# A change to a kernel

A Trainium2 kernel in raw Bass. Each change is traced through the code before it is run; then its result is given, and at the end why.

## The inputs

From the reference program:

~~~python
kernel_name = 'mk_adj_preln_d2_adj_r2_9d97a6'
_drawn_inputs = setup_inputs
def setup_inputs(seed: int=0):
    np.random.seed(seed)
    _w = jnp.asarray
    def _rec_inputs():
        import jax
        import jax.numpy as jnp
        _gk = jax.random.key(seed)
        x = -0.0002928 + 1 * jax.random.normal(jax.random.fold_in(_gk, 1), (8192, 128), jnp.float32)
        _a = jax.random.bernoulli(jax.random.fold_in(_gk, 2), 0.00195312, (8192, 8192))
        _a = jnp.logical_or(_a, jnp.swapaxes(_a, -1, -2))
        _a = jnp.logical_or(_a, jnp.eye(8192, dtype=bool))
        adj = _a.astype(jnp.int32)
        return (x, adj)
    x, adj = _rec_inputs()
    def _L0_gnn_setup():
        import jax, jax.numpy as jnp
        import numpy as np
        N = 8192
        D = 128
        key = jax.random.key(seed)
        k1, k2, k3, k4 = jax.random.split(key, 4)
        x = jax.random.normal(k1, (N, D), dtype=jnp.float32)
        adj = jax.random.randint(k2, (N, N), 0, 2, dtype=jnp.int32)
        W = jax.random.normal(k3, (D, D), dtype=jnp.float32) * 0.05
        b = jax.random.normal(k4, (D,), dtype=jnp.float32) * 0.05
        return {'x': x, 'adj': adj, 'W': W, 'b': b}
    _L0_gnn_all = _L0_gnn_setup()
    _L0_gnn_in = {k: v for k, v in _L0_gnn_all.items() if k in ('W', 'b')}
    del _L0_gnn_all
    def _L1_gnn_setup():
        import jax, jax.numpy as jnp
        import numpy as np
        N = 4096
        F_IN = 128
        F_OUT = 128
        ALPHA = 0.2
        NEG_BIG = -9000000000000000.0
        key = jax.random.key(seed)
        k1, k2, k3, k4 = jax.random.split(key, 4)
        h = jax.random.normal(k1, (N, F_IN), dtype=jnp.float32)
        adj = jax.random.randint(k2, (N, N), 0, 2, dtype=jnp.int32)
        W = jax.random.normal(k3, (F_IN, F_OUT), dtype=jnp.float32) * (1.414 / np.sqrt(F_IN))
        a = jax.random.normal(k4, (2 * F_OUT, 1), dtype=jnp.float32) * (1.414 / np.sqrt(2 * F_OUT))
        return {'h': h, 'adj': adj, 'W': W, 'a': a}
    _L1_gnn_all = _L1_gnn_setup()
    _L1_gnn_in = {k: v for k, v in _L1_gnn_all.items() if k in ('W', 'a')}
    del _L1_gnn_all
    return {'x': x, 'adj': adj, 'L0_gnn_W': _L0_gnn_in['W'], 'L0_gnn_b': _L0_gnn_in['b'], 'L1_gnn_W': _L1_gnn_in['W'], 'L1_gnn_a': _L1_gnn_in['a']}
def setup_inputs(seed=0):
    import zlib
    import numpy as np
    out = dict(_drawn_inputs(seed))
    spreads = {}
    factors = {}
    for name, (base, spread) in spreads.items():
        noise = np.random.default_rng([zlib.crc32(name.encode()), seed]).standard_normal(out[name].shape)
        drawn = base * np.exp(spread * noise) if base else spread * noise
        out[name] = jnp.asarray(drawn.astype(out[name].dtype))
    for name, factor in factors.items():
        out[name] = (out[name] * factor).astype(out[name].dtype)
    return out
~~~

## The kernel

This version passes the check below. Parts that the changes do not touch are left out, as marked.

~~~python
from contextlib import ExitStack
import concourse.bass as bass
from concourse import mybir
P = 128
LEAK = 0.2
LN_EPS = 1e-5
LIFT = 36.0
LO_SCALE = 2048.0
GATE = 64.0
ALU = mybir.AluOpType
ACT = mybir.ActivationFunctionType
F32 = mybir.dt.float32
# ... lines 13 to 16 left out
def two_layer_gnn(nc, x, adj, w0t, b0, w1, a, out):
    D = x.shape[2]
    BLOCKS = adj.shape[0]
    CHUNKS = adj.shape[1]
    TJ = adj.shape[3]
    BLK = adj.shape[4]
    JT = CHUNKS * TJ
    QUARTERS = 4
    QC = CHUNKS // QUARTERS
    ADJ_RING = 5
    EQ_RING = 2 * QC
    GT_RING = 2 * QC
    SEG = 4
    HW = 2 * D + 1
    YW = D + 1
    NQ = BLOCKS * QUARTERS
    assert TJ * P == BLK and BLOCKS * TJ == JT and QC == 4 and BLOCKS == CHUNKS
    strips, segments, segment_at = [], [], {}
# ... lines 35 to 43 left out
        first = s + 1 if s < BLOCKS - 1 else 0
        for lo in range(first, BLOCKS, SEG):
            add_segment(lo, min(lo + SEG, BLOCKS), ("upper", s))
        strips.append((s, first, BLOCKS))
    LOWER = BLOCKS - 1
    strip_last_segment = {m: z for z, (m, _, _) in enumerate(segments)}
    units_before, n = [], 0
    for _, lo, hi in segments:
# ... lines 52 to 55 left out
    def strip_of_upper(s):
        return LOWER + BLOCKS - 1 - s
# ... lines 58 to 62 left out
    with ctx:
# ... lines 64 to 67 left out
        def sem(name):
            return ctx.enter_context(nc.semaphore(name))
# ... lines 70 to 72 left out
        eq = sb("eq", [P, EQ_RING, TJ, BLK], BF16)
# ... lines 74 to 76 left out
        strip_mask = sb("strip_mask", [P, SEG, TJ, BLK], U8)
        prob = sb("prob", [P, TJ, BLK], F32)
        r_row = sb("r_row", [P, 2, BLK], F32)
        strip_sum = sb("strip_sum", [P, 2, TJ, YW], F32)
        low_in = sb("low_in", [P, 2, TJ, YW], F32)
        xb = sb("xb", [P, TJ, D], F32)
        x1 = sb("x1", [P, 2, TJ, D], F32)
        agg_raw = low_in[:].rearrange("p r t f -> p (r t f)")[:, 0:TJ * HW].rearrange("p (t f) -> p t f", t=TJ)
        agg = sb("agg", [P, TJ, D], F32)
        feat_t = sb("feat_t", [P, TJ, P], F32)
        stats = sb("stats", [P, JT, 6], F32)
        mean_var = sb("mean_var", [P, JT, 2], F32)
        rstd = sb("rstd", [P, JT], F32)
        rdeg = sb("rdeg", [P, TJ], F32)
        g_col = sb("g_col", [P, JT], F32)
        v_col = sb("v_col", [P, TJ], F32)
        fin_rec = sb("fin_rec", [P, TJ], F32)
        ident = sb("ident", [P, P], F32)
        w0t_s = sb("w0t_s", [P, D], F32)
        w1_s = sb("w1_s", [P, D], F32)
        b_s = sb("b_s", [P, D], F32)
        a_s = sb("a_s", [P, 2, D], F32)
        wa = sb("wa", [P, 2], F32)
        wa_rep = sb("wa_rep", [P, 2, P], F32)
# ... lines 101 to 103 left out
        g_bias, f_bias, r_bias = cst[:, 0:1], cst[:, 1:2], cst[:, 2:3]
        gate_bias, eps = cst[:, 3:4], cst[:, 4:5]
        neg = feat_t
        pos = agg
        junk = agg
        bank = 512
        agg_ps = ps("agg_ps", [P, TJ, bank])
        strip_ps = ps("strip_ps", [P, 2, bank])
        turn_ps = ps("turn_ps", [P, bank])
        proj_ps = ps("proj_ps", [P, bank])
        def strip_out(i):
            return strip_ps[:, i // 2, (i % 2) * YW:(i % 2 + 1) * YW]
# ... lines 116 to 121 left out
        rows_stored = [sem(f"rows_stored{r}") for r in range(2)]
        sums_stored = [sem(f"sums_stored{r}") for r in range(2)]
        r_loaded = [sem(f"r_loaded{r}") for r in range(2)]
        rest_loaded = [sem(f"rest_loaded{r}") for r in range(2)]
        out_stored = sem("out_stored")
        ident_zero = sem("ident_zero")
        ident_made = sem("ident_made")
# ... lines 129 to 131 left out
        ln_std = sem("ln_std")
        ln_low = sem("ln_low")
        h_made = sem("h_made")
        wa_made = sem("wa_made")
        norm_made = sem("norm_made")
# ... lines 137 to 142 stand in the diff
        bits_made = sem("bits_made")
        masks_made = sem("masks_made")
        eq_used = sem("eq_used")
        agg_taken = sem("agg_taken")
        agg_made = sem("agg_made")
        turn_done = sem("turn_done")
        turn_taken = sem("turn_taken")
        proj_done = sem("proj_done")
        x1_made = sem("x1_made")
        dev_ready = sem("dev_ready")
        std_made = sem("std_made")
        h1_made = sem("h1_made")
        v_made = sem("v_made")
        gf_made = sem("gf_made")
        u_made = sem("u_made")
        y_made = sem("y_made")
        r_made = sem("r_made")
# ... lines 160 to 165 stand in the diff
        block = ctx.enter_context(nc.Block())
        @block.sync
        def _(sp):
            def load_adj(g):
                if g >= ADJ_RING:
                    sp.wait_ge(eq_made, g - ADJ_RING + 1)
                    sp.wait_ge(gt_made, g - ADJ_RING + 1)
                sp.dma_start(adj_in[:, g % ADJ_RING], adj[g // CHUNKS, g % CHUNKS])\
                  .then_inc(adj_loaded[g % ADJ_RING], 16)
            def store_bits(Q):
                t, q = divmod(Q, QUARTERS)
                sp.wait_ge(bits_made, Q + 1)
                sp.dma_start(gt_dram[t, :, q * QC:(q + 1) * QC, :], bits_out[:, Q % 2])\
                  .then_inc(bits_stored[Q % 2], 16)
            def load_bits(z):
                m, lo, hi = segments[z]
# ... lines 182 to 200 left out
            def load_r(s):
                if s > BLOCKS - 3:
                    return
                for r in range(2):
                    sp.wait_ge(rows_stored[r], 32 * BLOCKS // 2)
                sp.wait_ge(prob_made, units_upto_strip[strip_of_upper(s + 2)])
                sp.dma_start(r_row[:, s % 2, :], r_dram[s]).then_inc(r_loaded[s % 2], 16)
            def load_rest(s):
                if s <= BLOCKS - 3:
                    sp.wait_ge(out_made, BLOCKS - 2 - s)
                    sp.dma_start(x1[:, s % 2], x1_dram[s]).then_inc(rest_loaded[s % 2], 16)
                if s < BLOCKS - 1:
                    for r in range(2):
                        sp.wait_ge(sums_stored[r], 16 * ((LOWER + 1 - r) // 2))
                    sp.dma_start(low_in[:, s % 2], low_dram[s]).then_inc(rest_loaded[s % 2], 16)
# ... lines 216 to 233 stand in the diff
                    if q == 0 and t >= 2:
                        store_rows(t - 2)
                    if q == 1 and t >= 3:
                        store_sums(t - 3)
            for s in range(BLOCKS - 1, -1, -1):
                load_r(s)
                for z in segment_at.get(("upper", s), []):
                    load_bits(z)
                if s == BLOCKS - 1:
                    store_rows(BLOCKS - 1)
                    store_sums(LOWER - 1)
# ... lines 245 to 251 left out
        def _(pool):
            nc.gpsimd.memset(ident[:], 0.0).then_inc(ident_zero, 1)
            nc.gpsimd.memset(ones[:], 1.0).then_inc(ident_zero, 1)
            nc.gpsimd.memset(h[:, :, 2 * D:HW], 1.0).then_inc(ident_zero, 1)
# ... lines 256 to 259 left out
            nc.gpsimd.affine_select(out=ident[:], in_=ident[:], compare_op=ALU.not_equal, fill=1.0, base=0,
                                    pattern=[[-1, P]], channel_multiplier=1).then_inc(ident_made, 1)
            pool.wait_ge(const_loaded, 16 * 5)
            for t in range(BLOCKS):
                pool.wait_ge(xblk_loaded, 16 * (t + 1))
# ... lines 265 to 270 stand in the diff
                n = JT // QUARTERS
                act.dma_start(y[:, q * n:(q + 1) * n, 0:D],
                              x[q * n:(q + 1) * n].rearrange("t p d -> p t d")).then_inc(x_loaded[q], 16)
            act.dma_start(w1_s[:], w1).then_inc(const_loaded, 16)
            act.dma_start(w0t_s[:], w0t).then_inc(const_loaded, 16)
            act.dma_start(b_s[:], b0.partition_broadcast(P)).then_inc(const_loaded, 16)
# ... lines 277 to 284 stand in the diff
                    nc.scalar.activation(gt[:, g % GT_RING], adj_in[:, g % ADJ_RING], ACT.Sigmoid,
                                         bias=gate_bias, scale=GATE).then_inc(gt_made, 1)
            def split_h(q):
                n = JT // QUARTERS
                j = slice(q * n, (q + 1) * n)
                act.wait_ge(ln_stat, q + 1)
                nc.scalar.activation(rstd[:, j], mean_var[:, j, 1], ACT.Sqrt, bias=eps).then_inc(ln_std, 1)
                act.wait_ge(ln_low, q + 1)
                nc.scalar.activation(h[:, j, D:2 * D], y[:, j, 0:D], ACT.Copy, scale=LO_SCALE).then_inc(h_made, 1)
            def take_strip(m):
                act.wait_ge(prob_used, units_upto_strip[m])
                if 2 <= m < LOWER + 2:
                    act.wait_ge(sums_stored[m % 2], 16 * (m // 2))
                if m >= LOWER + 2:
                    act.wait_ge(out_made, m - LOWER - 1)
                for b in range(2):
                    last = nc.scalar.activation(strip_sum[:, m % 2, 2 * b:2 * b + 2, :],
                                                strip_ps[:, b, 0:2 * YW].rearrange("p (t f) -> p t f", t=2),
                                                ACT.Copy)
                last.then_inc(strip_taken, 1)
            def take_turn(n):
                t, second = divmod(n, 2)
                act.wait_ge(turn_done, 3 * t + second + 1)
                if second == 0 and t >= 1:
                    act.wait_ge(turn_done, 3 * t)
                if second == 1:
# ... lines 311 to 361 stand in the diff
                    act.wait_ge(neg_made, BLOCKS - 1 - s)
                    nc.scalar.activation(neg[:], neg[:], ACT.Exp).then_inc(exp_made, 1)
                take_strip(strip_of_upper(s))
            act.wait_ge(neg_made, BLOCKS)
            nc.scalar.activation(neg[:], neg[:], ACT.Exp).then_inc(exp_made, 1)
        @block.vector
        def _(dve):
            links = [0]
            def link(instruction):
                links[0] += 1
                instruction.then_inc(dve_step, 1)
                dve.wait_ge(dve_step, links[0])
            def layer_norm_x(q):
                n = JT // QUARTERS
                js = slice(q * n, (q + 1) * n)
                dve.wait_ge(x_loaded[q], 16)
                for j in range(q * n, (q + 1) * n):
                    last = nc.vector.bn_stats(stats[:, j, :], y[:, j, 0:D])
                link(last)
                for j in range(q * n, (q + 1) * n):
                    last = nc.vector.bn_aggr(mean_var[:, j, :], stats[:, j, :])
                last.then_inc(ln_stat, 1)
                dve.wait_ge(ln_stat, q + 1)
                dve.wait_ge(ln_std, q + 1)
                link(nc.vector.reciprocal(rstd[:, js], rstd[:, js]))
                for j in range(q * n, (q + 1) * n):
                    last = nc.vector.tensor_scalar(y[:, j, 0:D], y[:, j, 0:D], mean_var[:, j, 0:1],
                                                   rstd[:, j:j + 1], ALU.subtract, ALU.mult)
                link(last)
                link(nc.vector.tensor_scalar(h[:, js, 0:D], y[:, js, 0:D], 0.0, None, ALU.max))
# ... lines 392 to 399 stand in the diff
                    nc.vector.tensor_scalar(eq[:, g % EQ_RING], adj_in[:, g % ADJ_RING], 1.0, None,
                                            ALU.is_equal).then_inc(eq_made, 1)
            def pack(Q):
                dve.wait_ge(gt_made, QC * (Q + 1))
                if Q >= 2:
                    dve.wait_ge(bits_stored[Q % 2], 16 * (Q // 2))
                half = slice((Q % 2) * QC, (Q % 2 + 1) * QC)
                g4 = gt[:, half].rearrange("p c (h k) f -> p (c h) k f", k=2).bitcast(I32)
                nc.vector.scalar_tensor_tensor(out=g4[:, :, 0, :], in0=g4[:, :, 0, :], scalar=1, in1=g4[:, :, 1, :],
                                               op0=ALU.logical_shift_left,
                                               op1=ALU.bitwise_or).then_inc(pairs_made, 1)
                dve.wait_ge(pairs_made, Q + 1)
                g2 = gt[:, half].bitcast(I32)
# ... lines 413 to 419 stand in the diff
                    if m < LOWER or s == BLOCKS - 1:
                        dve.wait_ge(r_made, s + 1)
                    if m > LOWER and s <= BLOCKS - 3:
                        dve.wait_ge(r_loaded[s % 2], 16 * ((BLOCKS - 1 - s) // 2))
                dve.wait_ge(bits_loaded[z % 2], 16 * (z // 2 + 1))
                if z >= 1:
                    dve.wait_ge(prob_made, units_before[z])
                for k in range(TJ):
                    last = nc.vector.tensor_scalar(
                        strip_mask[:, 0:hi - lo, k, :].bitcast(I32), bits_in[:, z % 2, 0:hi - lo, :].bitcast(I32),
# ... lines 430 to 450 stand in the diff
                    dve.wait_ge(turn_done, 3 * e - 1)
                nc.vector.reciprocal(rdeg[:], agg_raw[:, :, 2 * D])
                nc.vector.scalar_tensor_tensor(out=agg[:], in0=agg_raw[:, :, D:2 * D], scalar=1.0 / LO_SCALE,
                                               in1=agg_raw[:, :, 0:D], op0=ALU.mult,
                                               op1=ALU.add).then_inc(agg_made, 1)
            def residual_norm(e):
                dve.wait_ge(agg_made, e + 1)
                dve.wait_ge(proj_done, 2 * e + 1)
                dve.wait_ge(xb_made, e + 1)
                if e >= 2:
                    dve.wait_ge(rows_stored[e % 2], 32 * (e // 2))
                for i in range(TJ):
                    last = nc.vector.scalar_tensor_tensor(out=x1[:, e % 2, i, :], in0=proj_ps[:, i * D:(i + 1) * D],
                                                          scalar=rdeg[:, i:i + 1], in1=xb[:, i, :],
                                                          op0=ALU.mult, op1=ALU.add)
                last.then_inc(x1_made, 1)
                dve.wait_ge(x1_made, e + 1)
                for i in range(TJ):
                    last = nc.vector.bn_stats(stats[:, i, :], x1[:, e % 2, i, :])
                link(last)
# ... lines 471 to 476 stand in the diff
                for i in range(TJ):
                    last = nc.vector.tensor_scalar(agg[:, i, :], x1[:, e % 2, i, :], mean_var[:, i, 0:1],
                                                   rstd[:, i:i + 1], ALU.subtract, ALU.mult)
                link(last)
                nc.vector.tensor_scalar(agg[:], agg[:], 0.0, None, ALU.max).then_inc(h1_made, 1)
            def logits(e):
                dve.wait_ge(proj_done, 2 * e + 2)
                if e >= 1:
                    dve.wait_ge(gf_made, e)
                for i in range(TJ):
                    last = nc.vector.tensor_tensor_reduce(junk[:, i, :], proj_ps[:, i * D:(i + 1) * D], a_s[:, 1, :],
                                                          1.0, 0.0, ALU.mult, ALU.add, v_col[:, i:i + 1])
                last.then_inc(v_made, 1)
                dve.wait_ge(turn_done, 3 * e + 3)
                if e >= 2:
# ... lines 492 to 538 stand in the diff
                        nc.vector.tensor_scalar(cst[:, 0:1], vmax[:], LEAK - 1.0, LIFT, ALU.mult,
# ... lines 540 to 616 stand in the diff
                if second:
                    pe.wait_ge(turn_taken, 2 * e + 1)
                elif e >= 1:
                    pe.wait_ge(u_made, e)
                else:
                    pe.wait_ge(norm_taken, 1)
                for i in range(TJ):
                    mm = nc.tensor.transpose(turn_ps[:, i * P:(i + 1) * P], agg[:, i, :], ident[:])
                mm.then_inc(turn_done, 1)
            def project(n):
                e, second = divmod(n, 2)
                pe.wait_ge(turn_taken, n + 1)
                if second:
                    pe.wait_ge(x1_made, e + 1)
                elif e >= 1:
                    pe.wait_ge(y_made, e)
                for i in range(TJ):
                    mm = nc.tensor.matmul(proj_ps[:, i * D:(i + 1) * D], feat_t[:, i, :],
                                          (w1_s if second else w0t_s)[:], start=True, stop=True)
                mm.then_inc(proj_done, 1)
            pe.wait_ge(ident_made, 1)
# ... lines 638 to 654 stand in the diff
                        nc.tensor.matmul(turn_ps[:, 0:1], wa_rep[:, 1, :], wa[:, 1:2],
# ... lines 656 to 662 stand in the diff
    from concourse.bass_utils import run_bass_kernel_spmd
    n, d = x.shape
    blocks, tj, p = 16, 4, 128
    chunks = n // (tj * p)
    blk = n // blocks
    a5 = np.ascontiguousarray(adj.reshape(blocks, blk, chunks, tj, p).transpose(0, 2, 4, 3, 1))
# ... lines 669 to 682 left out
~~~

## The check

Each version is built for the chip and then run in the instruction-level simulator with its race detector on. The run must end, and the outputs must be finite and agree with the reference within bounds. A version can fail by a data race, a semaphore race, a deadlock, NaN or inf, wrong values, a read of memory that it has not written, or a refusal by the build. The simulator fills memory that was never written with NaN and refuses most reads of bytes that still belong to an earlier tile.

## Change 1, to the kernel above

~~~diff
--- before.py
+++ after.py
@@ -137,6 +137,7 @@
         norm_taken = sem("norm_taken")
         vmax_made = sem("vmax_made")
         dve_step = sem("dve_step")
+        pool_step = sem("pool_step")
         eq_made = sem("eq_made")
         gt_made = sem("gt_made")
         pairs_made = sem("pairs_made")
@@ -160,6 +161,8 @@
         prob_made = sem("prob_made")
         prob_used = sem("prob_used")
         strip_taken = sem("strip_taken")
+        total_made = sem("total_made")
+        rec_made = sem("rec_made")
         neg_made = sem("neg_made")
         exp_made = sem("exp_made")
         out_made = sem("out_made")
@@ -216,18 +219,17 @@
             def store_out(s):
                 sp.wait_ge(out_made, BLOCKS - s)
                 sp.dma_start(out[s * TJ:(s + 1) * TJ].rearrange("t p d -> p t d"), pos[:]).then_inc(out_stored, 16)
-            for g in range(ADJ_RING):
+            for g in range(ADJ_RING + QC):
                 load_adj(g)
             for t in range(BLOCKS + 1):
                 for q in range(QUARTERS):
                     Q = t * QUARTERS + q
+                    for g in range((Q + 1) * QC + ADJ_RING, (Q + 2) * QC + ADJ_RING):
+                        if g < BLOCKS * CHUNKS:
+                            load_adj(g)
                     if t < BLOCKS:
-                        for g in range(Q * QC, (Q + 1) * QC):
-                            if g + ADJ_RING < BLOCKS * CHUNKS:
-                                load_adj(g + ADJ_RING)
                         store_bits(Q)
-                    nt, nq = divmod(Q + 1, QUARTERS)
-                    for z in segment_at.get((nt, nq), []):
+                    for z in segment_at.get(divmod(Q + 1, QUARTERS), []):
                         load_bits(z)
                     if q == 3 and t < BLOCKS:
                         load_x_block(t)
@@ -265,6 +267,40 @@
                 for i in range(TJ):
                     last = nc.gpsimd.tensor_tensor(xb[:, i, :], xb[:, i, :], b_s[:], ALU.add)
                 last.then_inc(xb_made, 1)
+            links = [0]
+            def link(instruction):
+                links[0] += 1
+                instruction.then_inc(pool_step, 1)
+                pool.wait_ge(pool_step, links[0])
+            for s in range(BLOCKS - 1, -1, -1):
+                m = strip_of_upper(s)
+                slot = s % 2
+                pool.wait_ge(strip_taken, m + 1)
+                if s == BLOCKS - 1:
+                    pool.wait_ge(x1_made, BLOCKS)
+                else:
+                    pool.wait_ge(rest_loaded[slot],
+                                 32 * ((BLOCKS - 1 - s) // 2) + (16 if s % 2 == BLOCKS % 2 else 0))
+                total = strip_sum[:, m % 2]
+                if s < BLOCKS - 1:
+                    nc.gpsimd.tensor_tensor(total, total, low_in[:, slot], ALU.add).then_inc(total_made, 1)
+                else:
+                    nc.gpsimd.memset(ident[:, 0:1], 0.0).then_inc(total_made, 1)
+                link(nc.gpsimd.tensor_scalar(x1[:, slot], x1[:, slot], -1.0, None, ALU.add))
+                pool.wait_ge(rec_made, BLOCKS - s)
+                for i in range(TJ):
+                    last = nc.gpsimd.tensor_scalar(neg[:, i, :], total[:, i, 0:D], fin_rec[:, i:i + 1], 0.0,
+                                                   ALU.mult, ALU.min)
+                last.then_inc(neg_made, 1)
+                if s < BLOCKS - 1:
+                    pool.wait_ge(out_stored, 16 * (BLOCKS - 1 - s))
+                for i in range(TJ):
+                    last = nc.gpsimd.tensor_scalar(pos[:, i, :], total[:, i, 0:D], fin_rec[:, i:i + 1], 0.0,
+                                                   ALU.mult, ALU.max)
+                link(last)
+                link(nc.gpsimd.tensor_tensor(pos[:], pos[:], x1[:, slot], ALU.add))
+                pool.wait_ge(exp_made, BLOCKS - s)
+                nc.gpsimd.tensor_tensor(pos[:], pos[:], neg[:], ALU.add).then_inc(out_made, 1)
         @block.scalar
         def _(act):
             for q in range(QUARTERS):
@@ -277,8 +313,9 @@
             act.dma_start(a_s[:, 0, :], a[0].partition_broadcast(P)).then_inc(const_loaded, 16)
             act.dma_start(a_s[:, 1, :], a[1].partition_broadcast(P)).then_inc(const_loaded, 16)
             act.wait_ge(ident_made, 1)
-            def gates(Q):
-                for g in range(Q * QC, (Q + 1) * QC):
+            def gate(Q, p):
+                g = Q * QC + p
+                if Q < NQ:
                     act.wait_ge(adj_loaded[g % ADJ_RING], 16 * (g // ADJ_RING + 1))
                     if Q >= 2:
                         act.wait_ge(bits_made, Q - 1)
@@ -311,51 +348,58 @@
                     act.wait_ge(proj_done, 2 * t + 1)
                 nc.scalar.activation(feat_t[:].rearrange("p t f -> p (t f)"), turn_ps[:],
                                      ACT.Copy).then_inc(turn_taken, 1)
+            def take_sums(t):
+                act.wait_ge(eq_used, CHUNKS * (t + 1))
+                if t >= 1:
+                    act.wait_ge(agg_made, t)
+                nc.scalar.activation(agg_raw, agg_ps[:, :, 0:HW], ACT.Copy).then_inc(agg_taken, 1)
+            def std(e):
+                act.wait_ge(dev_ready, e + 1)
+                nc.scalar.activation(rstd[:, 0:TJ], mean_var[:, 0:TJ, 1], ACT.Sqrt, bias=eps).then_inc(std_made, 1)
+            def factors(e):
+                if e == 0:
+                    act.wait_ge(vmax_made, 2)
+                js = slice(e * TJ, (e + 1) * TJ)
+                act.wait_ge(v_made, e + 1)
+                nc.scalar.activation(g_col[:, js], v_col[:], ACT.Exp, bias=g_bias, scale=1.0 - LEAK)
+                nc.scalar.activation(y[:, js, D], v_col[:], ACT.Exp, bias=f_bias, scale=LEAK).then_inc(gf_made, 1)
+                act.wait_ge(u_made, e + 1)
+                nc.scalar.activation(r_row[:, e % 2, :], r_row[:, e % 2, :], ACT.Exp, bias=r_bias,
+                                     scale=LEAK - 1.0).then_inc(r_made, 1)
+                act.wait_ge(gf_made, e + 1)
+                for i in range(TJ):
+                    last = nc.scalar.activation(y[:, e * TJ + i, 0:D], proj_ps[:, i * D:(i + 1) * D],
+                                                ACT.Copy, scale=y[:, e * TJ + i, D:YW])
+                last.then_inc(y_made, 1)
             split_h(0)
-            gates(0)
+            for p in range(QC):
+                gate(0, p)
             for t in range(BLOCKS + 1):
                 e = t - 1
                 for q in range(QUARTERS):
+                    Q = t * QUARTERS + q
+                    if q == 0 and e >= 0:
+                        take_sums(e)
+                    if q == 0 and t >= 3:
+                        take_strip(t - 3)
+                    gate(Q + 1, 0)
                     if t == 0 and q + 1 < QUARTERS:
                         split_h(q + 1)
-                    if t * QUARTERS + q + 1 < NQ:
-                        gates(t * QUARTERS + q + 1)
-                    if q == 0:
-                        if 0 <= t - 3:
-                            take_strip(t - 3)
-                        if e >= 0:
-                            take_turn(2 * e)
+                    if q == 1 and e >= 0:
+                        take_turn(2 * e)
+                    if q == 3 and e >= 0:
+                        take_turn(2 * e + 1)
+                    gate(Q + 1, 1)
+                    if q == 2 and e >= 0:
+                        std(e)
+                    gate(Q + 1, 2)
+                    if q == 3 and e >= 0:
+                        factors(e)
+                    gate(Q + 1, 3)
                     if q == 3 and t == 0:
                         act.wait_ge(norm_made, 1)
                         nc.scalar.activation(vmax[:], turn_ps[:, 0:1], ACT.Sqrt, scale=float(D))\
                           .then_inc(norm_taken, 1)
-                    if q == 1 and e >= 0:
-                        act.wait_ge(dev_ready, e + 1)
-                        nc.scalar.activation(rstd[:, 0:TJ], mean_var[:, 0:TJ, 1], ACT.Sqrt,
-                                             bias=eps).then_inc(std_made, 1)
-                    if q == 2 and e >= 0:
-                        take_turn(2 * e + 1)
-                    if q == 3 and e >= 0:
-                        if e == 0:
-                            act.wait_ge(vmax_made, 2)
-                        js = slice(e * TJ, (e + 1) * TJ)
-                        act.wait_ge(v_made, e + 1)
-                        nc.scalar.activation(g_col[:, js], v_col[:], ACT.Exp, bias=g_bias, scale=1.0 - LEAK)
-                        nc.scalar.activation(y[:, js, D], v_col[:], ACT.Exp, bias=f_bias,
-                                             scale=LEAK).then_inc(gf_made, 1)
-                        act.wait_ge(u_made, e + 1)
-                        nc.scalar.activation(r_row[:, e % 2, :], r_row[:, e % 2, :], ACT.Exp, bias=r_bias,
-                                             scale=LEAK - 1.0).then_inc(r_made, 1)
-                        act.wait_ge(gf_made, e + 1)
-                        for i in range(TJ):
-                            last = nc.scalar.activation(y[:, e * TJ + i, 0:D], proj_ps[:, i * D:(i + 1) * D],
-                                                        ACT.Copy, scale=y[:, e * TJ + i, D:YW])
-                        last.then_inc(y_made, 1)
-                    if q == 3 and t < BLOCKS:
-                        act.wait_ge(eq_used, CHUNKS * (t + 1))
-                        if t >= 1:
-                            act.wait_ge(agg_made, t)
-                        nc.scalar.activation(agg_raw, agg_ps[:, :, 0:HW], ACT.Copy).then_inc(agg_taken, 1)
             take_strip(LOWER - 1)
             for s in range(BLOCKS - 1, -1, -1):
                 if s < BLOCKS - 1:
@@ -392,8 +436,9 @@
                 nc.vector.scalar_tensor_tensor(out=y[:, js, 0:D], in0=y[:, js, 0:D], scalar=0.0,
                                                in1=h[:, js, 0:D], op0=ALU.max, op1=ALU.subtract)\
                     .then_inc(ln_low, 1)
-            def equals(Q):
-                for g in range(Q * QC, (Q + 1) * QC):
+            def equal(Q, p):
+                g = Q * QC + p
+                if Q < NQ:
                     dve.wait_ge(adj_loaded[g % ADJ_RING], 16 * (g // ADJ_RING + 1))
                     if g >= EQ_RING:
                         dve.wait_ge(eq_used, g - EQ_RING + 1)
@@ -413,7 +458,7 @@
                 nc.vector.scalar_tensor_tensor(out=bits_out[:, Q % 2].bitcast(I32), in0=g2[:, :, 0, :], scalar=2,
                                                in1=g2[:, :, 2, :], op0=ALU.logical_shift_left,
                                                op1=ALU.bitwise_or).then_inc(bits_made, 1)
-            def weights(z):
+            def unpack(z):
                 m, lo, hi = segments[z]
                 s = strips[m][0]
                 if lo == strips[m][1]:
@@ -430,21 +475,17 @@
                         TJ - 1 - k, 0x01010101, ALU.logical_shift_right, ALU.bitwise_and)
                 last.then_inc(masks_made, 1)
                 dve.wait_ge(masks_made, z + 1)
-                def column_block(b):
-                    for k in range(TJ):
-                        if units_before[z] > 0:
-                            dve.wait_ge(prob_used, b * TJ + (units_before[z] + k - TJ + 1))
-                        nc.vector.scalar_tensor_tensor(
-                            out=prob[:, k, :], in0=r_row[:, s % 2, :],
-                            scalar=g_col[:, bass.ds(b * TJ + (lo * TJ + k), 1)],
-                            in1=strip_mask[:, bass.ds(b, 1), k, :].rearrange("p o f -> p (o f)"),
-                            op0=ALU.max, op1=ALU.mult).then_inc(prob_made, 1)
-                if hi - lo == 1:
-                    column_block(0)
-                else:
-                    assert units_before[z] > 0
-                    with dve.Fori(0, hi - lo) as b:
-                        column_block(b)
+            def weights(z, b):
+                m, lo, hi = segments[z]
+                s = strips[m][0]
+                for k in range(TJ):
+                    if units_before[z] > 0 or (isinstance(b, int) and b > 0):
+                        dve.wait_ge(prob_used, b * TJ + (units_before[z] + k - TJ + 1))
+                    nc.vector.scalar_tensor_tensor(
+                        out=prob[:, k, :], in0=r_row[:, s % 2, :],
+                        scalar=g_col[:, bass.ds(b * TJ + (lo * TJ + k), 1)],
+                        in1=strip_mask[:, bass.ds(b, 1), k, :].rearrange("p o f -> p (o f)"),
+                        op0=ALU.max, op1=ALU.mult).then_inc(prob_made, 1)
             def sum_halves(e):
                 dve.wait_ge(agg_taken, e + 1)
                 if e >= 1:
@@ -471,6 +512,7 @@
                 for i in range(TJ):
                     last = nc.vector.bn_aggr(mean_var[:, i, :], stats[:, i, :])
                 last.then_inc(dev_ready, 1)
+            def second_norm(e):
                 dve.wait_ge(dev_ready, e + 1)
                 dve.wait_ge(std_made, e + 1)
                 link(nc.vector.reciprocal(rstd[:, 0:TJ], rstd[:, 0:TJ]))
@@ -492,47 +534,46 @@
                     dve.wait_ge(rows_stored[e % 2], 32 * (e // 2))
                 nc.vector.tensor_scalar(r_row[:, e % 2, :], turn_ps[:], vmax[:, 0:1], 0.0,
                                         ALU.add, ALU.max).then_inc(u_made, 1)
-            def finish(s):
+            dve.wait_ge(ident_made, 1)
+            def invert(s):
                 m = strip_of_upper(s)
-                slot = s % 2
-                dve.wait_ge(strip_taken, m + 1)
+                dve.wait_ge(total_made, BLOCKS - s)
                 if s < BLOCKS - 1:
-                    dve.wait_ge(rest_loaded[slot], 32 * ((BLOCKS - 1 - s) // 2) + (16 if s % 2 == BLOCKS % 2 else 0))
-                total = strip_sum[:, m % 2]
-                if s < BLOCKS - 1:
-                    link(nc.vector.tensor_tensor(total, total, low_in[:, slot], ALU.add))
-                link(nc.vector.reciprocal(fin_rec[:], total[:, :, D]))
-                if s < BLOCKS - 1:
-                    dve.wait_ge(out_stored, 16 * (BLOCKS - 1 - s))
-                for i in range(TJ):
-                    last = nc.vector.tensor_scalar(neg[:, i, :], total[:, i, 0:D], fin_rec[:, i:i + 1], 0.0,
-                                                   ALU.mult, ALU.min)
-                last.then_inc(neg_made, 1)
-                for i in range(TJ):
-                    last = nc.vector.tensor_scalar(pos[:, i, :], total[:, i, 0:D], fin_rec[:, i:i + 1], 0.0,
-                                                   ALU.mult, ALU.max)
-                link(last)
-                link(nc.vector.tensor_tensor(pos[:], pos[:], x1[:, slot], ALU.add))
-                dve.wait_ge(exp_made, BLOCKS - s)
-                nc.vector.scalar_tensor_tensor(out=pos[:], in0=neg[:], scalar=-1.0, in1=pos[:],
-                                               op0=ALU.add, op1=ALU.add).then_inc(out_made, 1)
-            dve.wait_ge(ident_made, 1)
+                    dve.wait_ge(out_made, BLOCKS - 1 - s)
+                nc.vector.reciprocal(fin_rec[:], strip_sum[:, m % 2, :, D]).then_inc(rec_made, 1)
             layer_norm_x(0)
-            equals(0)
+            for p in range(QC):
+                equal(0, p)
             for t in range(BLOCKS + 1):
                 e = t - 1
                 for q in range(QUARTERS):
-                    if t == 0 and q + 1 < QUARTERS:
-                        layer_norm_x(q + 1)
-                    if t * QUARTERS + q + 1 < NQ:
-                        equals(t * QUARTERS + q + 1)
-                    if t < BLOCKS:
-                        pack(t * QUARTERS + q)
+                    Q = t * QUARTERS + q
+                    z = segment_at.get((t, q), [None])[0]
+                    blocks = 0 if z is None else segments[z][2] - segments[z][1]
+                    for p in range(QC):
+                        equal(Q + 1, p)
+                        if t == 0 and q + 1 < QUARTERS and p == 0:
+                            layer_norm_x(q + 1)
+                        if e >= 0:
+                            if (q, p) == (0, 1):
+                                sum_halves(e)
+                            if (q, p) == (2, 0):
+                                residual_norm(e)
+                            if (q, p) == (2, 2):
+                                second_norm(e)
+                            if (q, p) == (3, 3):
+                                logits(e)
+                        if p == 0 and blocks:
+                            unpack(z)
+                        if p == 2 and t < BLOCKS:
+                            pack(Q)
+                        if p < blocks:
+                            weights(z, p)
                     if t == 0 and q == 3:
                         dve.wait_ge(const_loaded, 16 * 5)
                         for k in range(2):
-                            link(nc.vector.tensor_tensor_reduce(junk[:, k, :], w1_s[:], a_s[:, k, :], 1.0, 0.0, ALU.mult,
-                                                                ALU.add, wa[:, k:k + 1]))
+                            link(nc.vector.tensor_tensor_reduce(junk[:, k, :], w1_s[:], a_s[:, k, :], 1.0, 0.0,
+                                                                ALU.mult, ALU.add, wa[:, k:k + 1]))
                             last = nc.vector.tensor_scalar(wa_rep[:, k, :], ones[:], wa[:, k:k + 1], None, ALU.mult)
                         last.then_inc(wa_made, 1)
                         dve.wait_ge(norm_taken, 1)
@@ -540,77 +581,85 @@
                                                 ALU.add).then_inc(vmax_made, 1)
                         nc.vector.tensor_scalar(cst[:, 1:2], vmax[:], -LEAK, LIFT, ALU.mult,
                                                 ALU.add).then_inc(vmax_made, 1)
-                    if e >= 0:
-                        if q == 0:
-                            sum_halves(e)
-                        if q == 1:
-                            residual_norm(e)
-                        if q == 3:
-                            logits(e)
-                    for z in segment_at.get((t, q), []):
-                        weights(z)
             for s in range(BLOCKS - 1, -1, -1):
                 for z in segment_at.get(("upper", s), []):
-                    weights(z)
+                    unpack(z)
+                    if segments[z][2] - segments[z][1] == 1:
+                        weights(z, 0)
+                    else:
+                        with dve.Fori(0, segments[z][2] - segments[z][1]) as b:
+                            weights(z, b)
                 if s < BLOCKS - 1:
-                    finish(s + 1)
-            finish(0)
+                    invert(s + 1)
+            invert(0)
         @block.tensor
         def _(pe):
-            def aggregate(Q):
-                t, q = divmod(Q, QUARTERS)
-                if t == 0:
-                    pe.wait_ge(h_made, q + 1)
-                if q == 0 and t >= 1:
-                    pe.wait_ge(agg_taken, t)
-                def chunk(c, first=False, last=False):
-                    pe.wait_ge(eq_made, c + (Q * QC + 1))
-                    for k in range(TJ):
-                        for i in range(TJ):
-                            mm = nc.tensor.matmul(
-                                agg_ps[:, i, 0:HW],
-                                eq[:, bass.ds(c + (Q * QC) % EQ_RING, 1), k,
-                                   i * P:(i + 1) * P].rearrange("p o f -> p (o f)"),
-                                h[:, bass.ds(c * TJ + (q * QC * TJ + k), 1), :].rearrange("p o f -> p (o f)"),
-                                start=(first and k == 0), stop=(last and k == TJ - 1))
-                    mm.then_inc(eq_used, 1)
-                if q == 0:
-                    chunk(0, first=True)
-                with pe.Fori(1 if q == 0 else 0, QC - 1 if q == QUARTERS - 1 else QC) as c:
-                    chunk(c)
-                if q == QUARTERS - 1:
-                    chunk(QC - 1, last=True)
-            def attend(z):
-                m, lo, hi = segments[z]
-                s, first_block, end_block = strips[m]
-                if lo == first_block:
-                    if m >= 1:
-                        pe.wait_ge(strip_taken, m)
-                    pe.wait_ge(y_made, min(s + 1, BLOCKS) if m < LOWER else BLOCKS)
-                def column_block(b, first=False, last=False):
-                    for k in range(TJ):
-                        pe.wait_ge(prob_made, b * TJ + (units_before[z] + k + 1))
-                        for i in range(TJ):
-                            mm = nc.tensor.matmul(
-                                strip_out(i), prob[:, k, i * P:(i + 1) * P],
-                                y[:, bass.ds(b * TJ + (lo * TJ + k), 1), :].rearrange("p o f -> p (o f)"),
-                                start=(first and k == 0 and i % 2 == 0), stop=(last and k == TJ - 1),
-                                skip_group_check=True)
-                        mm.then_inc(prob_used, 1)
-                is_first, is_last = lo == first_block, hi == end_block
-                head, tail = (1 if is_first else 0), (hi - lo - 1 if is_last else hi - lo)
-                if is_first and is_last and hi - lo == 1:
-                    column_block(0, True, True)
-                else:
-                    if is_first:
-                        column_block(0, first=True)
-                    if tail - head == 1:
-                        column_block(head)
-                    elif tail > head:
-                        with pe.Fori(head, tail) as b:
-                            column_block(b)
-                    if is_last:
-                        column_block(hi - lo - 1, last=True)
+            def aggregate(Q, c, first=False, last=False):
+                q = Q % QUARTERS
+                pe.wait_ge(eq_made, c + (Q * QC + 1))
+                for k in range(TJ):
+                    for i in range(TJ):
+                        mm = nc.tensor.matmul(
+                            agg_ps[:, i, 0:HW],
+                            eq[:, bass.ds(c + (Q * QC) % EQ_RING, 1), k,
+                               i * P:(i + 1) * P].rearrange("p o f -> p (o f)"),
+                            h[:, bass.ds(c * TJ + (q * QC * TJ + k), 1), :].rearrange("p o f -> p (o f)"),
+                            start=(first and k == 0), stop=(last and k == TJ - 1))
+                mm.then_inc(eq_used, 1)
+            def attend(z, b, first=False, last=False):
+                _, lo, _ = segments[z]
+                for k in range(TJ):
+                    pe.wait_ge(prob_made, b * TJ + (units_before[z] + k + 1))
+                    for i in range(TJ):
+                        mm = nc.tensor.matmul(
+                            strip_out(i), prob[:, k, i * P:(i + 1) * P],
+                            y[:, bass.ds(b * TJ + (lo * TJ + k), 1), :].rearrange("p o f -> p (o f)"),
+                            start=(first and k == 0 and i % 2 == 0), stop=(last and k == TJ - 1),
+                            skip_group_check=True)
+                    mm.then_inc(prob_used, 1)
+            def quarter(Q, z, middle):
+                chunks = 0 if Q is None else QC
+                blocks = 0 if z is None else segments[z][2] - segments[z][1]
+                ends = {}
+                if Q is not None:
+                    if Q < QUARTERS:
+                        pe.wait_ge(h_made, Q + 1)
+                    if Q % QUARTERS == 0:
+                        ends.setdefault(0, {})["agg_first"] = True
+                        if Q:
+                            pe.wait_ge(agg_taken, Q // QUARTERS)
+                    if Q % QUARTERS == QUARTERS - 1:
+                        ends.setdefault(QC - 1, {})["agg_last"] = True
+                if z is not None:
+                    m, lo, hi = segments[z]
+                    s, first_block, end_block = strips[m]
+                    if lo == first_block:
+                        ends.setdefault(0, {})["strip_first"] = True
+                    if hi == end_block:
+                        ends.setdefault(blocks - 1, {})["strip_last"] = True
+                def position(p, has_block, end):
+                    if chunks:
+                        aggregate(Q, p, end.get("agg_first", False), end.get("agg_last", False))
+                    if has_block:
+                        if "strip_first" in end:
+                            if m >= 1:
+                                pe.wait_ge(strip_taken, m)
+                            pe.wait_ge(y_made, s + 1 if m < LOWER else BLOCKS)
+                        attend(z, p, "strip_first" in end, "strip_last" in end)
+                p, total = 0, max(chunks, blocks)
+                while p < total:
+                    if middle and p == total // 2:
+                        middle()
+                    stop = p + 1
+                    while stop < total and p not in ends and stop not in ends and (stop < blocks) == (p < blocks) \
+                            and not (middle and stop == total // 2):
+                        stop += 1
+                    if stop - p == 1:
+                        position(p, p < blocks, ends.get(p, {}))
+                    else:
+                        with pe.Fori(p, stop) as c:
+                            position(c, p < blocks, {})
+                    p = stop
             def turn(n):
                 e, second = divmod(n, 2)
                 pe.wait_ge(h1_made if second else agg_made, e + 1)
@@ -638,17 +687,17 @@
             for t in range(BLOCKS + 1):
                 e = t - 1
                 for q in range(QUARTERS):
-                    if t < BLOCKS:
-                        aggregate(t * QUARTERS + q)
+                    z = segment_at.get((t, q), [None])[0]
+                    def project_first():
+                        project(2 * e)
+                    def project_second():
+                        project(2 * e + 1)
+                        nc.tensor.matmul(turn_ps[:], wa_rep[:, 0, :], feat_t[:].rearrange("p t f -> p (t f)"),
+                                         start=True, stop=True).then_inc(turn_done, 1)
+                    middle = {1: project_first, 3: project_second}.get(q) if e >= 0 else None
+                    quarter(t * QUARTERS + q if t < BLOCKS else None, z, middle)
                     if e >= 0 and q in (0, 2):
                         turn(2 * e + q // 2)
-                    for z in segment_at.get((t, q), []):
-                        attend(z)
-                    if e >= 0 and q in (0, 2):
-                        project(2 * e + q // 2)
-                    if e >= 0 and q == 2:
-                        nc.tensor.matmul(turn_ps[:], wa_rep[:, 0, :], feat_t[:].rearrange("p t f -> p (t f)"),
-                                         start=True, stop=True).then_inc(turn_done, 1)
                     if t == 0 and q == 3:
                         pe.wait_ge(const_loaded, 16 * 5)
                         pe.wait_ge(wa_made, 1)
@@ -656,7 +705,7 @@
                                          start=True, stop=True).then_inc(norm_made, 1)
             for s in range(BLOCKS - 1, -1, -1):
                 for z in segment_at.get(("upper", s), []):
-                    attend(z)
+                    quarter(None, z, None)
 def kernel(x, adj, L0_gnn_W, L0_gnn_b, L1_gnn_W, L1_gnn_a):
     import numpy as np
     import concourse.bacc as bacc
~~~

### Trace

1. The diff in order.
 - New semaphores: `pool_step`, `total_made`, `rec_made`.
 - Sync: nine `adj` chunks are loaded first. Iteration Q then loads chunks 4Q+9..4Q+12 before `store_bits(Q)`.
 - Pool: after the `xb` loop it takes over the final stage. It touches `strip_sum`, `low_in`, `x1`, `neg` (`feat_t`), `pos` (`agg`) and `ident[:, 0:1]`, and raises `total_made`, `neg_made` and `out_made`.
 - Scalar: single `gate(Q, p)` calls, with `take_sums`, `std`, `factors` and `take_turn` moved between them.
 - Vector: `equal(Q, p)`, `unpack(z)`, `weights(z, b)`, a split `residual_norm`/`second_norm`, and `invert` in place of `finish`.
 - Tensor: `quarter` interleaves `aggregate` and `attend`. `project` moves into the middle of quarters 1 and 3.

2. Can the adjacency ring lock? Before the loops, g=8 waits for `eq_made` and `gt_made` 4, which `equal(0, p)` and `gate(0, p)` give. Iteration Q waits up to 4Q+8, the work of `equal(Q+1, 3)` and `gate(Q+1, 3)`. Those need chunk 4Q+7, and iteration Q-1 loaded up to 4Q+8. `gate(Q+1, ..)` waits for `bits_made` Q, made by `pack(Q-1)` one iteration earlier. `pack(Q)` needs `gt_made` 4Q+4, finished in iteration Q-1. No cycle appears.

3. Can the epoch chain lock? Take t=5, e=4.
 - Scalar `take_sums(4)` waits for `eq_used` 80, the end of t=4. Tensor's first chunk at t=5 waits for `agg_taken` 5. Vector's `sum_halves(4)` at (0,1) gives `agg_made` 5, and `turn(8)` follows quarter 0.
 - `take_turn(8)` runs at q=1. `project(8)` at position 2 waits for `turn_taken` 9 and `y_made` 4, which `factors(3)` gave at t=4. `residual_norm(4)` at (2,0) then has `proj_done` 9.
 - `std(4)` sits after gate 1 of q=2, and `second_norm(4)` at (2,2). `turn(9)` ends quarter 2. `project(9)` needs positions 0 and 1 of q=3, whose weights Vector issued before `logits(4)` at (3,3).
 - Sync's load in that iteration waits for `gate(Q+1, 3)`, behind `factors(4)`. The bits Vector needs were requested an iteration earlier. The order is consistent.

4. The last epoch has no chunks. `middle` is called only if `total` is above 0. `take_strip(t - 3)` and the `LOWER` counts suggest strip 14 runs at t=16, over 15 blocks in segments of 3, 4, 4 and 4. For q=3, `total // 2` is 2 and `project_second` runs. The segment-building lines are left out, but these constants agree.

5. Are `start` flags and `prob` counts right? Positions in `ends` are split off from `pe.Fori`, so the first and last flags reach single calls. Strip 0 with one block receives both. `weights` with integer b>0 waits even when `units_before` is 0: b=1, k=0 asks for `prob_used` 1. That frees slot k=0 exactly. The upper loops have `units_before` above 0.

6. Pool's final stage, s=15: m=15 and slot=1. It waits for `strip_taken` 16 and `x1_made` 16. The memset of `ident` follows all transposes, because strip 15 is consumed by later Tensor matmuls and the Trainium skill's TensorE page says matmuls complete in program order. Its operands are all in SBUF, so Pool's lack of PSUM access does not matter.

7. Handshake: `total_made` 1, `invert(15)` raises `rec_made` 1, Pool raises `neg_made` 1, Scalar raises `exp_made` 1, Pool raises `out_made` 1. For s=14, `rest_loaded[0]` is asked for 16, the `low_in` load only. For s=13, 32; for s=12, 48 = 16+32. Scalar's `take_strip(17)` waits for `out_made` 1, after its first Exp. There is no cycle. Algebraically, x1-1 plus positive part plus exp(neg) equals the removed formula.

8. Who else still reads what Pool now writes? The removed `finish` only read `x1[:, slot]`. The new line writes it: `link(nc.gpsimd.tensor_scalar(x1[:, slot], x1[:, slot], -1.0, None, ALU.add))`. Block 15's x1 is in slot 1. It is also a DMA source: `rest_loaded` later brings `x1_dram[s]` back, and `residual_norm` waits for `rows_stored[e % 2]` at `32 * (e // 2)` before it overwrites `x1[:, e % 2]`. `logits` waits on the same count before overwriting `r_row`. So `store_rows` makes two 16-count DMAs per block, one from `r_row` and one from `x1`. The body of `store_rows` is left out. `load_r` demands `32 * BLOCKS // 2` = 256 per slot, 8 blocks times 32, so blocks 14 and 15 are stored in full too.

9. Is the read of `x1[:, 1]` by `store_rows(15)` ordered before Pool's write? Sync issues it in the tail at s=15, after the bits of upper strip 15 are requested. It would be ordered if Pool's waits led back to `rows_stored[1]` at 256.
 - `x1_made` 16 is Vector's write of x1, before the store.
 - `strip_taken` 16 comes from `take_strip(15)`, which waits for `prob_used` and `sums_stored[1]` at 112, the store of strip 13.
 - Vector's weights for s=15 wait for `r_made` and `bits_loaded`. Those bits were requested before the store. `r_loaded` is asked for only when `s <= BLOCKS - 3`.
 - `logits(15)` and `residual_norm(15)` ask for `rows_stored[1]` 224 only, blocks 1 to 13.
 Nothing reaches 256. Sync's issue order does not help here either, since every Sync transfer whose full semaphore count Pool's waits reach was issued before the store.

10. Was this protected before? The first later writer of `x1[:, 1]` was the s=13 reload. It follows `load_r(13)` on Sync, as far as the printed pieces show, and that waits for 256. The in-place subtraction adds an earlier writer with no such wait. For s=14, slot 0, the waits printed for Pool do not name `rows_stored[0]` either, and the place of `load_rest` is left out.

11. Remaining Pool accesses: `pos` is rewritten after `out_stored`, and the rewrite of `neg` follows `rec_made`, which `invert` raises after waiting for the `out_made` of Pool's own read. `total` is read after `rec_made`, which follows `total_made`. `fin_rec` is rewritten after `out_made`. These are ordered.

12. Weighing: no deadlock was found and the arithmetic agrees. The fault is the unordered pair on `x1[:, 1]`: the DMA read by the store of block 15 against Pool's in-place add. In time the store probably ends first, so values would stay right, but a race detector judges by ordering. The left-out body of `store_rows` is the remaining doubt, though its counts fix two transfers per block. The forecast is a data race.

Verdict before the run: it fails with a data race (chance of passing: 17 in 100).

### Result

The version failed with a data race.

~~~text
RaceCondition: Single-core race (core 0)
WRITE(x1) without proper synchronization with prior op READ(x1) that updates rows_stored1 to 240, but this WRITE only waited on rows_stored1 >= 224. The prior op is SDMA packets on HWDGE queue of SP (qSPDynamicHW) engines 0,1,2,3,4,5,6,7,8,9,10,11,12,13,14,15 (#438 on engine 0).
Prior Instruction I-1288 :  SP DMACopy wait:S[x1_made]>=16 out=[dt.float32@x1_rows_set+983040:[[512, 128], [1, 512]]] in=[dt.float32@x1_set+512:[[1024, 128], [1, 512]]] queue=qSPDynamicHW mode=Copy oob_is_err=True cce_op=AluOpType.bypass single_packet=False ant_dge_precooked=True  update:S[rows_stored1]+=16
Current Instruction I-1695 :  PL TensorScalarPtr out=[dt.float32@x1_set+512:[[1024, 128], [1, 512]]] in=[dt.float32@x1_set+512:[[1024, 128], [1, 512]], -1] op0=AluOpType.add reverse0=False op1=AluOpType.bypass reverse1=False apply_transpose=False is_tensor_scalar_addr=False is_scalar_tensor_tensor=False is_tensor_tensor_scan=False negate_second_output=False  update:S[pool_step]++1
~~~

## Trying a fix

Steps 8 to 10 found this fault: the x1 store that brings `rows_stored1` to 240 is ordered only up to 224 before Pool's in-place subtraction. Pool must wait for all 256 of its slot, which covers blocks 15 and 14.

~~~diff
--- before.py
+++ after.py
@@ -287,4 +287,5 @@
                 else:
                     nc.gpsimd.memset(ident[:, 0:1], 0.0).then_inc(total_made, 1)
+                pool.wait_ge(rows_stored[slot], 32 * BLOCKS // 2)
                 link(nc.gpsimd.tensor_scalar(x1[:, slot], x1[:, slot], -1.0, None, ALU.add))
                 pool.wait_ge(rec_made, BLOCKS - s)
~~~

Each slot receives eight blocks times 32, so 256 is reachable and leaves no store of `x1` outstanding. The store of block 15 precedes every Sync wait on `out_made` in the printed order, so the new wait should close no cycle. Later iterations find it already met. The remaining risk is another unordered pair in Pool's final stage that this race hid, or one resting on left-out lines; the printed waits for `strip_sum`, `neg`, `pos` and `low_in` look complete. Chance of passing: 80 in 100.

The patched version passed the check.

The run confirms that the wait for 256 removes the reported race and locks nothing; the patched version was not run on a chip. It cures the fault. The try's remark that later iterations find the wait already met is plain from s=13 down; at s=14 it is Pool's first wait on `rows_stored[0]`. No run tested the need for the wait in slot 0 alone. The wait also holds the subtraction back for the `r_row` store that likely shares the count. Subtracting 1 from `pos` after `x1` is added would leave the DMA's source unwritten.

## Why change 1 failed

The rule that decides is the message's: a write must be ordered after an earlier read of the same bytes. The Trainium skill's DMA page adds that only the full completion count shows a transfer ended. In the kernel before the change, Vector's `finish` only read x1, so these lines needed no such wait.

On a chip the order is equally absent, so `x1_dram[15]` could receive decremented values. The only printed reader, `load_rest`, fetches `x1_dram[s]` for `s <= BLOCKS - 3`, at most 13, and Pool's own value is untouched by a DMA read. So likely only the checker objects; not run, and `store_rows` is left out.

The trace in hindsight. Steps 8 and 9 decided it, and both hold: the message confirms the DMA read of x1 and the count that Pool's waits reach, and its increment of 16 fits the two stores per block that step 8 inferred. Step 12 expected right values from timing alone; the stronger ground, that `load_rest` never fetches block 15, was missed. Steps 4, 8 and 10 leaned on left-out lines: segment building, `store_rows`, and the place of `load_rest`. Step 10's doubt about slot 0 at s=14 is not settled by the message; the patched version waits there as well. The absence of a deadlock in steps 2, 3 and 7 is supported by the patched version, which keeps that schedule and adds one wait on Pool.

To carry over. When a change turns a read of a buffer into an in-place write, list the DMAs that still read that buffer and check that the new writer's waits reach the last transfer's full semaphore count, not the count before it.
